# A change to a kernel

A Trainium2 kernel in raw Bass. Each change is traced through the code before it is run; then its result is given, and at the end why.

## The inputs

From the reference program:

~~~python
kernel_name = 'mk_seq_preln_d2_jaxref_r8_d9a99d'
~~~

The reference program's inputs, by name, type and shape:

~~~text
L0_attn_x: float32 [4, 1024, 128]
L0_attn_Wq: float32 [128, 128]
L0_attn_Wk: float32 [128, 128]
L0_attn_Wv: float32 [128, 128]
L0_attn_Wo: float32 [128, 128]
L0_ffn_Wq: float32 [128, 512]
L0_ffn_Wk: float32 [128, 512]
L0_ffn_Wv: float32 [128, 512]
L0_ffn_Wqa: float32 [128, 64]
L0_ffn_Wqb: float32 [64, 512]
L0_ffn_Wka: float32 [128, 64]
L0_ffn_Wkb: float32 [64, 512]
L0_ffn_Wg1a: float32 [128, 16]
L0_ffn_Wg1b: float32 [16, 512]
L0_ffn_bg1: float32 [512]
L0_ffn_Wg2a: float32 [128, 16]
L0_ffn_Wg2b: float32 [16, 512]
L0_ffn_bg2: float32 [512]
L0_ffn_We: float32 [128, 4]
L0_ffn_Wga: float32 [128, 64]
L0_ffn_Wgb: float32 [64, 512]
L0_ffn_norm_w: float32 [64]
L0_ffn_Wo: float32 [512, 128]
L1_attn_Wqkv_w: float32 [128, 384]
L1_attn_Wqkv_b: float32 [384]
L1_attn_out_w: float32 [128, 128]
L1_attn_out_b: float32 [128]
L1_attn_W_static: float32 [16, 8, 8]
L1_attn_Lambda_raw: float32 [16, 8, 8]
L1_attn_Gamma: float32 [16, 8, 8]
L1_attn_gate_w1: float32 [128, 64]
L1_attn_gate_b1: float32 [64]
L1_attn_gate_w2: float32 [64, 16]
L1_attn_gate_b2: float32 [16]
L1_ffn_Wg: float32 [16, 128]
L1_ffn_We_gate: float32 [16, 64, 128]
L1_ffn_We_up: float32 [16, 64, 128]
L1_ffn_We_down: float32 [16, 128, 64]
L1_ffn_Ws_gate: float32 [256, 128]
L1_ffn_Ws_up: float32 [256, 128]
L1_ffn_Ws_down: float32 [128, 256]
L1_ffn_Wsg: float32 [1, 128]
~~~

## The kernel

This version passes the check below. Parts that the changes do not touch are left out, as marked.

~~~python
from contextlib import ExitStack
import numpy as np
import concourse.bass as bass
from concourse import mybir
ALU = mybir.AluOpType
ACT = mybir.ActivationFunctionType
AX = mybir.AxisListType
F32 = mybir.dt.float32
BF16 = mybir.dt.bfloat16
P = 128
BANK = 512
EPS = 1e-5
HEADS, HD = 16, 8
GROUP = 4
GROUPS = HEADS // GROUP
WINDOW = 64
GLA_HEADS, GLA_D = 8, 64
PAIRS = GLA_HEADS // 2
GLA_CHUNK = 64
ROUTES = 4
# ... lines 21 to 25 left out
SPLIT = 3
# ... lines 27 to 31 left out
        self.sem, self.known, self.count, self.at = sem, known, 0, {}
    def up(self, event, by=1):
        self.count += by
        self.at[event] = self.count
        return self.sem
# ... lines 37 to 41 left out
    def wait_ge(self, signal, event):
        value = signal.value(event)
        if value > self.passed.get(signal, 0):
            self.passed[signal] = value
            self.e.wait_ge(signal.sem, value)
def constant_columns():
    r = np.arange(P)[:, None]
    c = np.arange(P)[None, :]
    mid = (r < GLA_CHUNK) * np.ones((1, 1))
    out = {
        "ident": r == c,
        "eps": np.full((P, 1), EPS),
# ... lines 54 to 60 stand in the diff
        "tril": (r <= c) * 1.0,
        "gate_sum": np.concatenate([(r <= c) * 1.0 - mid, 1 - mid, mid], 1) / NORMALIZER,
        "half": np.concatenate([1 - mid, mid], 1) / NORMALIZER,
# ... lines 64 to 72 left out
           for f in range(EXPERTS // 2 + 1)]
    sel[-1] = ((r % n == EXPERTS) & (r < SPLIT * n)) * np.ones((1, P))
# ... lines 75 to 81 stand in the diff
    for half, a in enumerate(range(0, (n + 1) * P, BANK)):
        c = min(a + BANK, (n + 1) * P)
# ... lines 84 to 86 left out
def build(nc, x_in, packed, x_out, place, batches, T, known):
    sizes = {k: a.shape[1] for k, a in packed.items()}
    NT = T // P
# ... lines 90 to 93 left out
    with ctx:
        def sb(name, shape, dt=F32):
            return ctx.enter_context(nc.sbuf_tensor(name, shape, dt))
        def signal(name):
            signals[name] = Signal(ctx.enter_context(nc.semaphore(name)), known and known[name])
            return signals[name]
        pe, dv, ac, gp, sp = (Queue(e) for e in (nc.tensor, nc.vector, nc.scalar, nc.gpsimd, nc.sync))
# ... lines 101 to 104 left out
        def carve(shape, dt=F32):
            n = int(np.prod(shape[1:]))
            words = n if dt == F32 else (n + 1) // 2
            ap = arena[0:shape[0], used[0]:used[0] + words]
            used[0] += words
            assert used[0] <= ARENA, used[0]
            if dt != F32:
                ap = ap.bitcast(dt)
            if len(shape) > 2:
                names = "abcdef"[:len(shape) - 1]
                ap = ap.rearrange(f"p ({' '.join(names)}) -> p {' '.join(names)}", **dict(zip(names, shape[1:])))
            return ap
        def w(name, a=0, b=None):
            layer, first, rows, cols = place[name]
            return regions[REGION_OF[layer]][0:rows, first + a:first + (cols if b is None else b)]
        x = sb("x", [P, TILES, P])
        ring = [ctx.enter_context(nc.psum_tensor(f"ring{i}", [P, 2 * BANK], F32)) for i in range(3)]
        accs = ctx.enter_context(nc.psum_tensor("accs", [P, 2 * BANK], F32))
        acc = [accs[:, i * BANK:(i + 1) * BANK] for i in range(2)]
        stats = sb("stats", [P, NT, 6])
        moments = sb("moments", [P, NT, 2])
# ... lines 126 to 139 stand in the diff
            n = sizes[layer]
            for a in range(0, n, 2048):
                b = min(n, a + 2048)
                nc.sync.dma_start(regions[REGION_OF[layer]][:, a:b], packed[layer][:, a:b]).then_inc(
                    weights_in[layer].up("all", 16), 16)
        def sp_load_x(b):
# ... lines 146 to 158 stand in the diff
        def end_of_stage(name):
            for q in (pe, dv, ac, gp, sp):
                q.e.drain().then_inc(stage_over.up(name), 1)
            for q in (pe, dv, ac, gp, sp):
# ... lines 163 to 169 left out
        def dve_norm_stats(s, b):
            if s == "a":
                dv.wait_ge(x_in_done[b], "all")
# ... lines 173 to 176 left out
        def dve_norm_root(s, b):
            dv.wait_ge(norm_root, (s, b, "root"))
# ... lines 179 to 214 left out
        def pe_norm_turn(s, b, h, ps):
            pe.wait_ge(weights_in["k"], "all")
            for n in range(4 * h, 4 * h + 4):
                pe.wait_ge(xn_made, (s, b, n))
                nc.tensor.transpose(ps[:, (n - 4 * h) * P:(n - 4 * h + 1) * P], xn[n % 4][:, :], ident).then_inc(
                    xn_turned.up((s, b, n)), 1)
        def act_norm_out(s, b, h, ps, out):
            ac.wait_ge(xn_turned, (s, b, 4 * h + 3))
            nc.scalar.activation(out[:, h * BANK:(h + 1) * BANK], ps[:, 0:BANK], ACT.Copy).then_inc(
                xnT_made.up((s, b, h)), 1)
        PARTS = ((0, 0), (0, 1), (0, 2), (1, 0), (1, 1), (2, 0))
        PLACES = {"q": (((0, 3, 1),), ((3, 2, 1),), ((5, 1, 1),)), "k": (((0, 2, 3), (5, 1, 1)), ((1, 2, 3),), ((2, 1, 1),))}
        SCORE = len(PARTS) * HD
# ... lines 228 to 235 stand in the diff
        a_rest = {s: carve([P, T]) for s in "qk"}
        a_values = [carve([P, NT, HEADS, HD + 1]) for i in range(2)]
        a_max = [carve([P, NT, EIGHT]) for i in range(2)]
        a_neg = carve([P, NT, SPLIT * EIGHT], BF16)
# ... lines 240 to 246 stand in the diff
        a_scratch = {s: nc.dram_tensor(f"a_scratch_{s}", (batches, len(PARTS), P, T), BF16, kind="Internal").ap() for s in "qk"}
        a_cleared, a_sums_cleared = signal("a_cleared"), signal("a_sums_cleared")
# ... lines 249 to 252 left out
        a_shift_there = [signal(f"a_shift_there_{i}") for i in range(2)]
        a_valued, a_values_made = signal("a_valued"), signal("a_values_made")
# ... lines 255 to 275 stand in the diff
                if u > 1:
# ... lines 277 to 322 stand in the diff
            half = lambda r, rows: slice(64 * r, 64 * r + rows)
            pair_of = lambda e, i: SIDES * e + i
            both = lambda ap: ap.rearrange("p (r c) -> p r c", r=2)
            def pe_wait_free(item):
                kind, b = item[0], item[1]
                if kind == "turn":
                    pe.wait_ge(xnT_made, (s, b, item[2]))
                elif kind in ("q", "k"):
                    pe.wait_ge(a_rest_made, (kind, b))
                elif kind == "v":
                    pe.wait_ge(a_values_made, (b, item[2]))
                elif kind == "M":
                    pe.wait_ge(a_max_taken, item)
                elif kind == "S":
# ... lines 337 to 342 stand in the diff
                    if item[2] < TILE_PAIRS:
                        pe.wait_ge(a_attT_made, (b, item[2]))
                    if item[2]:
                        pe.wait_ge(a_added, (b, item[2] - 1))
# ... lines 347 to 352 stand in the diff
                            nc.tensor.matmul(ps[half(c, 64), r * BANK:(r + 1) * BANK].rearrange("p (i c) -> p i c", c=P),
                                             ident_bf[2.0 ** 60][half(r, 64), 64 * r:64 * r + 64],
                                             w3[names[c]][half(r, 64), :].unsqueeze(1).to_broadcast([64, SIDES, P]),
                                             start=True, stop=False, skip_group_check=True)
                for item in order:
# ... lines 358 to 365 stand in the diff
                    elif kind in ("q", "k"):
# ... lines 367 to 378 left out
                        mm.then_inc(a_valued.up((b, h)), 1)
# ... lines 380 to 386 stand in the diff
                            for c in range(2):
                                a = n * P + (c - 1) * WINDOW
# ... lines 389 to 403 left out
                    elif kind == "W":
                        _, b, e, m = item
                        qs, ks = a_stacks["q"][b % 2], a_stacks["k"][b % 2]
                        pe.wait_ge(a_shift_there[unit(b, e) % 2], (b, e))
                        masks(ps, ("win_col", "win_col"))
                        for i in range(SIDES):
                            for c in range(2):
                                a = m * P + c * WINDOW
                                cols = min(P, T - a)
                                for r in range(2):
                                    o = r * BANK + i * P
                                    mm = nc.tensor.matmul(ps[half(c, 64), o:o + cols],
                                                          ks[half(r, SHIFT), pair_of(e, i), a:a + WINDOW],
                                                          qs[half(r, SHIFT), pair_of(e, i), a:a + cols], start=False,
                                                          stop=i == SIDES - 1, skip_group_check=True)
                        mm.then_inc(a_key_scored.up(item), 1)
                    elif kind == "V":
                        _, b, e, m = item
# ... lines 422 to 453 stand in the diff
                        if p < TILE_PAIRS:
                            pe.wait_ge(a_att_step, (b, p, "scaled"))
                            for n in range(2):
                                mm = nc.tensor.transpose(ps[:, n * P:(n + 1) * P], a_att[p % 2][:, n * P:(n + 1) * P], ident)
                            mm.then_inc(a_att_turned.up((b, p)), 1)
                        if p:
                            pe.wait_ge(a_attT_made, (b, p - 1))
                            for n in range(2):
                                mm = nc.tensor.matmul(ps[:, BANK + n * P:BANK + (n + 1) * P],
# ... lines 463 to 470 stand in the diff
                    if kind == "norm":
                        dve_norm_stats(s, item[1])
                    elif kind == "root":
# ... lines 474 to 480 stand in the diff
                        dv.wait_ge(a_split, (kind, b, "high"))
# ... lines 482 to 485 left out
                    elif kind == "v":
                        _, b, h = item
                        dv.wait_ge(a_valued, (b, h))
                        if b >= 2:
                            dv.wait_ge(a_weighed, (b - 2, 1, NT - 1))
# ... lines 491 to 493 left out
                    elif kind == "M":
                        _, b, e, n = item
                        u = unit(b, e)
                        dv.wait_ge(a_row_scored, item)
                        if u >= 2:
# ... lines 499 to 507 stand in the diff
                        dv.wait_ge(a_att_step, (b, p, "inv"))
                        if p >= 2:
                            dv.wait_ge(a_att_turned, (b, p - 2))
                        elif b:
                            dv.wait_ge(a_att_turned, (b - 1, TILE_PAIRS - 2 + p))
                        nc.vector.tensor_tensor(at[:, :].rearrange("p (h d) -> p h d", d=HD), view[:, :, 0:HD],
                                                inv[:, :].unsqueeze(2).to_broadcast([P, 2 * HEADS, HD]), ALU.mult).then_inc(
                            a_att_step.up((b, p, "scaled")), 1)
                    elif kind == "tp" and item[2]:
                        _, b, p = item
                        tiles = x[:, b * NT + 2 * (p - 1):b * NT + 2 * p, :].rearrange("p n d -> p (n d)")
                        dv.wait_ge(a_mixed, (b, p - 1))
                        nc.vector.tensor_tensor(tiles, tiles, ps[:, BANK:BANK + 2 * P], ALU.add).then_inc(
                            a_added.up((b, p - 1)), 1)
            def act_program():
                for item in order:
# ... lines 524 to 532 left out
                    elif kind in ("q", "k"):
# ... lines 534 to 537 left out
                        nc.scalar.activation(a_parts[kind][:, 0, :], ps[:, :], ACT.Copy).then_inc(
                            a_split.up((kind, b, "high")), 1)
                    elif kind == "mid":
                        _, b, side = item
# ... lines 542 to 547 stand in the diff
                        ac.wait_ge(a_neg_turned, (b, e))
                        if u >= 2:
                            ac.wait_ge(a_shift_there[u % 2], (b - 1, e))
                        nc.scalar.activation(a_neg_T[u % 2][:, :], ps[0:SPLIT * EIGHT, :], ACT.Copy).then_inc(
                            a_neg_T_made.up((b, e)), 1)
                        ac.wait_ge(a_neg_T_made, (b, e))
                        for r in range(2):
                            for a in range(SPLIT):
                                row = 64 * r + SCORE + a
                                first = (r * SPLIT + a) * SIDES
                                nc.scalar.dma_start(a_stacks["q"][b % 2][row:row + 1, SIDES * e:SIDES * (e + 1), :],
                                                    a_neg_T[u % 2][first:first + SIDES, :]).then_inc(
                                    a_shift_there[u % 2].up((b, e), 16), 16)
                    elif kind == "W":
                        u = step_of(*item[1:4])
                        ac.wait_ge(a_key_scored, item)
                        if u >= 3:
# ... lines 565 to 579 stand in the diff
                        if p >= 2:
                            ac.wait_ge(a_mixed, (b, p - 2))
                        elif b:
                            ac.wait_ge(a_mixed, (b - 1, TILE_PAIRS - 2 + p))
                        nc.scalar.activation(a_attT[p % 2][:, :], ps[:, 0:2 * P], ACT.Copy).then_inc(a_attT_made.up((b, p)), 1)
            def sp_program():
                for item in order:
                    kind = item[0]
                    if kind in ("q", "k"):
                        b = item[1]
                        for a in range(SPLIT):
                            if a < 2:
                                sp.wait_ge(a_split, (kind, b, ("high", "mid")[a]))
                            else:
                                sp.wait_ge(a_low_made, (kind, b))
                            for first, n, apart in PLACES[kind][a]:
                                blocks = a_scratch[kind][b].rearrange("i x t -> x i t")[
# ... lines 597 to 607 stand in the diff
                            nc.sync.dma_start(
                                a_stacks[side][b % 2][half(r, SCORE), SIDES * e:SIDES * (e + 1), :].rearrange("x p t -> x (p t)"),
                                rows[r, e]).then_inc(a_stack_there[b % 2, e].up((b, e), 16), 16)
            def pool_program():
                words = lambda ap: ap.rearrange("p h t -> p (h t)").bitcast(F32)
                for i in range(2):
                    for first in (32, 96):
                        nc.gpsimd.memset(words(a_stacks["k"][i][first:first + 32, :, :]), TWO_ONES).then_inc(
                            a_cleared.up((("shift", i) if first == 96 else ("shift", i, first))), 1)
                        gp.wait_ge(a_cleared, ("shift", i) if first == 96 else ("shift", i, first))
# ... lines 618 to 631 stand in the diff
                    elif kind == "M" and item[3] == NT - 1:
                        _, b, e, n = item
                        u = unit(b, e)
                        part = lambda a: a_neg[:, :, :].rearrange("p n (r a i) -> p n r a i", r=2, a=SPLIT)[:, :, :, a, :]
                        sides = lambda ap: ap.rearrange("p n (r i) -> p n r i", r=2)
                        view, left = sides(a_max[u % 2][:, :, :]), sides(a_neg_rest[:, :, :])
# ... lines 638 to 641 left out
                        nc.gpsimd.tensor_copy(part(0), view).then_inc(step(0), 1)
                        gp.wait_ge(a_neg_step, (b, e, 0))
                        nc.gpsimd.tensor_tensor(left, view, part(0), ALU.subtract).then_inc(step(1), 1)
# ... lines 645 to 648 left out
            def pool_low(side, b):
                gp.wait_ge(a_split, (side, b, "mid"))
# ... lines 651 to 661 left out
        PARTS = ((0, 0), (0, 1), (1, 0), (1, 1), (0, 2), (2, 0))
# ... lines 663 to 708 left out
        KEY_STEPS = [(c, j) for c in range(HALVES) for j in range((c + 1) * BANK // P)]
        def causal_order():
            units = [(b, g) for b in range(batches) for g in range(GROUPS)]
            maxima = lambda u: [("M", *u, n, k) for n in range(NT) for k in range(len(causal_pieces(n)))]
            loads = lambda b, side: [[("L", b, side, i)] for i in range(len(PARTS) // 2)]
# ... lines 714 to 718 left out
            finish = lambda b: [[("att", b, 0)], [("att", b, 1)]] + [
# ... lines 720 to 724 left out
            ahead = []
            for u in range(1, len(units)):
                rows = maxima(units[u])
# ... lines 728 to 731 left out
            lead, taken, done = 14, 0, 0
            ratio = (len(maxima(units[0])) + 1) / (2 * len(KEY_STEPS))
            late = None
            side = [[] for u in units for k in KEY_STEPS]
            for b in range(batches):
                at = b * GROUPS * len(KEY_STEPS)
# ... lines 738 to 755 left out
            for b, g in units:
                for k, (c, j) in enumerate(KEY_STEPS):
# ... lines 758 to 767 left out
                    late = ("V", b, g, c, j)
# ... lines 769 to 771 left out
        def causal():
            s = "c"
            order = causal_order()
            on_ring = ("turn", "q", "k", "gate1", "gate2", "beta", "vT", "v", "M", "S", "W", "att", "tp")
# ... lines 776 to 788 left out
            def pe_wait_free(item):
                kind, b = item[0], item[1]
                if kind == "turn":
                    pe.wait_ge(xnT_made, (s, b, item[2]))
                elif kind in ("q", "k"):
                    pe.wait_ge(c_split, (kind, b, "high"))
                elif kind == "gate1":
                    pe.wait_ge(c_gate_act, (b, "gelu"))
                elif kind == "gate2":
                    pe.wait_ge(c_gate_step, (b, "bias"))
                elif kind == "beta":
                    pe.wait_ge(c_gate_act, (b, "beta"))
                elif kind == "vT":
                    pe.wait_ge(c_vT_made, b)
                elif kind == "v":
                    pe.wait_ge(c_values_made, (b, item[2]))
                elif kind == "M":
                    pe.wait_ge(c_max_taken, item)
                elif kind == "S":
                    pe.wait_ge(c_neg_T_made, item[1:3])
                elif kind == "W":
                    pe.wait_ge(c_weights_made, item)
                elif kind == "att":
                    pe.wait_ge(c_att_step, (b, item[2], "scaled"))
                elif kind == "tp":
                    if item[2] < pairs:
                        pe.wait_ge(c_attT_made, (b, item[2]))
                    if item[2]:
                        pe.wait_ge(c_added, (b, item[2] - 1))
# ... lines 818 to 884 left out
                                    nc.tensor.matmul(o[r][:, width - P:width], w3["half_rows"][half(r, 64), 0:P],
                                                     w3["causal_row"][half(r, 64), 0:P], start=False, stop=False)
                                for r in range(2):
                                    mm = nc.tensor.matmul(o[r][:, width - 64:width], w3["half_rows"][half(r, 64), P:2 * P],
                                                          w3["causal_row"][half(r, 64), P:P + 64], start=False, stop=True)
# ... lines 890 to 910 left out
                                nc.tensor.matmul(ps[:, r * BANK:r * BANK + 64], w3["half_rows"][half(r, 64), 0:P],
                                                 w3["causal_col"][half(r, 64), 0:64], start=False, stop=False)
                            for r in range(2):
                                mm = nc.tensor.matmul(ps[:, r * BANK:r * BANK + P], w3["half_rows"][half(r, 64), P:2 * P],
                                                      w3["causal_col"][half(r, 64), 64:64 + P], start=False, stop=True)
# ... lines 916 to 1381 left out
        up, dn = two([P, BANK]), two([P, BANK])
# ... lines 1383 to 1472 left out
            def pe_wait_free(item):
                kind, t = item[0], item[1]
                if kind == "turn":
                    pe.wait_ge(xnT_made, (s, t, item[2]))
                elif kind == "logits":
                    pe.wait_ge(route_step, ((s, t), "less"))
                elif kind in ("rows_hot", "rows_w"):
                    pe.wait_ge(rows_made, (kind, t))
                elif kind == "low":
                    pe.wait_ge(low_made, item[1:3])
                elif kind == "gate":
                    pe.wait_ge(gate_made, item[1:4])
                elif kind == "z":
                    pe.wait_ge(z_act, (t, "size", 0))
                    pe.wait_ge(z_step, (t, "low", 1))
                elif kind == "mx":
                    pe.wait_ge(mix_made, (t, "tril"))
                    pe.wait_ge(hot_b_made, t)
                elif kind == "vk":
                    pe.wait_ge(v_made, (t, 0))
                    pe.wait_ge(k2_step, (t, "less"))
                elif kind == "sum":
                    pe.wait_ge(sum_exp, (t, item[2], "decay"))
                elif kind == "qk1":
                    pe.wait_ge(qk_decayed, (t, "k1"))
                elif kind == "qk2":
                    pe.wait_ge(qk_decayed, (t, "k2"))
                elif kind == "kt":
                    pe.wait_ge(k_nat_made, (t, 1))
                elif kind == "sc":
                    pe.wait_ge(gla_masked, (t, item[2]))
                elif kind == "kv":
                    pe.wait_ge(state_step, (t, "state", item[2]))
                elif kind == "fin":
                    if t < TILES:
                        pe.wait_ge(squared, (t, "log"))
                    if t:
                        pe.wait_ge(gla_added, t - 1)
# ... lines 1511 to 2008 left out
        def moe():
# ... lines 2010 to 2019 left out
            def pe_wait_free(item):
                kind, b = item[0:2]
                if kind == "turn":
                    pe.wait_ge(xnT_made, (s, b, item[2]))
                elif kind == "logits":
                    pe.wait_ge(route_step, ((s, b), "less"))
                    pe.wait_ge(shared_gate, b)
                elif kind == "rows":
                    pe.wait_ge(moe_rows_made, b)
                elif kind == "hidden":
                    pe.wait_ge(hidden_step, (item, "up"))
            def pe_program():
# ... lines 2032 to 2045 left out
                for item in order:
# ... lines 2047 to 2067 left out
                    elif kind == "hidden":
                        _, b, h, f = item
                        cols = slice(h * BANK, (h + 1) * BANK)
# ... lines 2071 to 2080 left out
                        nc.tensor.matmul(spread[:, :], w3["moe_bcast"][:, e * P:(e + 1) * P], moe_T[b % 2][:, cols],
                                         start=True, stop=True).then_inc(hidden_mm.up((item, "spread")), 1)
# ... lines 2083 to 2114 left out
                nc.vector.tensor_tensor(hot, hot, moe_hot[:, 1, :, :], ALU.add).then_inc(step("both"), 1)
# ... lines 2116 to 2158 left out
            def dve_add(item):
                _, b, h, f = item
                tiles = slice(b * NT + 4 * h, b * NT + 4 * h + 4)
# ... lines 2162 to 2164 left out
            def act_program():
                for item in order:
# ... lines 2167 to 2183 left out
                    elif kind == "rows":
# ... lines 2185 to 2188 left out
                        nc.scalar.activation(moe_T[b % 2][:, :], ps[:, :], ACT.Copy).then_inc(moe_rows_made.up(b), 1)
                    elif kind == "hidden":
                        i = index[item]
                        ac.wait_ge(hidden_mm, (item, "gate"))
                        if i >= 2:
                            ac.wait_ge(hidden_step, (items[i - 2], "weighed"))
                        nc.scalar.activation(act[i % 2][:, :], ps[:, 0:BANK], ACT.Silu).then_inc(silu_made.up(item), 1)
            def pool_program():
                nc.gpsimd.memset(keep16[:, :, :], 1.0).then_inc(moe_cleared.up("ones"), 1)
                nc.gpsimd.memset(moe_rows[:, :, :], 0.0).then_inc(moe_cleared.up("rows"), 1)
                gp.wait_ge(moe_cleared, "ones")
                nc.gpsimd.memset(keep16[:, :, 0:1], 0.0).then_inc(moe_cleared.up("all"), 1)
            def sp_program():
                for item in items:
                    _, b, h, f = item
                    if f == MOE_TILES - 1:
                        tiles = slice(b * NT + 4 * h, b * NT + 4 * h + 4)
                        sp.wait_ge(moe_added, (b, h))
                        nc.sync.dma_start(out_dram[:, tiles, :], x[:, tiles, :]).then_inc(stored.up("all", 16), 16)
            pe_program()
            dve_program()
# ... lines 2210 to 2224 stand in the diff
        gla()
        end_of_stage("b")
        sp_load("d")
# ... lines 2228 to 2230 left out
        sp.wait_ge(stored, "all")
    return {name: dict(s.at) for name, s in signals.items()}
# ... lines 2233 to 2239 stand in the diff
    for name, a in parts.items():
        layer, first, rows, cols = place[name]
        out[layer][:rows, first:first + cols] = a
    return out, place
def weight_columns(i):
    rows = lambda a: a.reshape(-1, P, a.shape[1]).transpose(1, 0, 2).reshape(P, -1)
# ... lines 2246 to 2257 left out
    first = np.zeros((P, 2 * P), np.float32)
    second = np.zeros((P, 2 * BANK), np.float32)
# ... lines 2260 to 2292 left out
def kernel(**inputs):
# ... lines 2294 to 2297 left out
    packed, place = pack({**constant_columns(), **weight_columns(i)})
    B, T = x.shape[0:2]
# ... lines 2300 to 2305 left out
~~~

## The check

Each version is built for the chip and then run in the instruction-level simulator with its race detector on. The run must end, and the outputs must be finite and agree with the reference within bounds. A version can fail by a data race, a semaphore race, a deadlock, NaN or inf, wrong values, a read of memory that it has not written, or a refusal by the build. The simulator fills memory that was never written with NaN and refuses most reads of bytes that still belong to an earlier tile.

## Change 1, to the kernel above

~~~diff
--- before.py
+++ after.py
@@ -54,7 +54,6 @@
         "win_row": ~((c > r % 64) & (c <= r % 64 + WINDOW)) * -(2.0 ** 60),
         "win_first": ~((c >= WINDOW) & (c <= r % 64 + WINDOW)) * -(2.0 ** 60),
         "win_col": ~((c >= r % 64) & (c < r % 64 + WINDOW)) * -(2.0 ** 60),
-        "pick": (r == 32 * (c // 9) + c % 9)[:, 0:4 * 9] * 1.0,
         "half_rows": np.concatenate([r % 64 == c, r % 64 + 64 == c], 1) * 100.0,
         "causal_row": np.concatenate([c > r % 64, c[:, 64:] > r % 64 + 64], 1) * -100.0,
         "causal_col": np.concatenate([r % 64 > c[:, :64], r % 64 + 64 > c], 1) * -100.0,
@@ -75,7 +74,8 @@
     out["moe_bcast"] = np.concatenate(sel, 1)
     return {k: np.asarray(v, np.float32) for k, v in out.items()}
 REGION_OF = {"k": "constants", "a": "small", "b": "large", "c": "small", "d": "large"}
-BF_CONSTANTS = ("win_row", "win_first", "win_col", "half_rows", "causal_row", "causal_col", "route_bcast", "moe_bcast")
+BF_EARLY = ("win_row", "win_first", "win_col")
+BF_LATE = ("half_rows", "causal_row", "causal_col", "route_bcast", "moe_bcast")
 ARENA = 40500
 def causal_pieces(n):
     out = []
@@ -126,14 +126,14 @@
         rstd = sb("rstd", [P, 4, NT])
         xn = [sb(f"xn{i}", [P, P]) for i in range(4)]
         xnT_0 = sb("xnT0", [P, T])
-        w3 = {n: sb(f"bf_{n}", [P, place[n][3]], BF16) for n in BF_CONSTANTS}
+        w3 = {n: sb(f"bf_{n}", [P, place[n][3]], BF16) for n in BF_EARLY + BF_LATE}
         ident = w("ident")
         ident_bf = {v: sb(f"ident_{i}", [P, P], BF16) for i, v in enumerate((1.0, 2.0 ** 60))}
         x_dram = x_in.rearrange("b (n p) d -> p (b n) d", p=P)
         out_dram = x_out.rearrange("b (n p) d -> p (b n) d", p=P)
         scratch = {s: nc.dram_tensor(f"scratch_{s}", (batches, SPLIT, P, T), BF16, kind="Internal").ap() for s in "qk"}
         whole = {s: nc.dram_tensor(f"whole_{s}", (batches, P, T), F32, kind="Internal").ap() for s in "qk"}
-        weights_in = {k: signal(f"weights_in_{k}") for k in "kasbcd"}
+        weights_in = {k: signal(f"weights_in_{k}") for k in "kastbcd"}
         x_in_done = [signal(f"x_in_{b}") for b in range(batches)]
         constants_made = signal("constants_made")
         def sp_load(layer):
@@ -146,13 +146,24 @@
             for n in range(0, NT, 4):
                 tiles = slice(b * NT + n, b * NT + n + 4)
                 nc.sync.dma_start(x[:, tiles, :], x_dram[:, tiles, :]).then_inc(x_in_done[b].up("all", 16), 16)
-        def act_constants(staged):
+        def sp_load_constants_early(staged):
+            nc.sync.dma_start(staged[:, 0:sizes["s"]], packed["s"]).then_inc(weights_in["s"].up("all", 16), 16)
+        def sp_load_constants_late(staged):
+            nc.sync.dma_start(staged[:, sizes["s"]:sizes["s"] + sizes["t"]], packed["t"]).then_inc(
+                weights_in["t"].up("all", 16), 16)
+        def act_constants_early(staged):
             ac.wait_ge(weights_in["k"], "all")
             for v, t in ident_bf.items():
                 nc.scalar.activation(t[:, :], ident, ACT.Copy, scale=v).then_inc(constants_made.up(v), 1)
             ac.wait_ge(weights_in["s"], "all")
-            for n in BF_CONSTANTS:
+            for n in BF_EARLY:
                 first = place[n][1]
+                nc.scalar.activation(w3[n][:, :], staged[:, first:first + place[n][3]], ACT.Copy).then_inc(
+                    constants_made.up("early"), 1)
+        def act_constants_late(staged):
+            ac.wait_ge(weights_in["t"], "all")
+            for n in BF_LATE:
+                first = sizes["s"] + place[n][1]
                 nc.scalar.activation(w3[n][:, :], staged[:, first:first + place[n][3]], ACT.Copy).then_inc(
                     constants_made.up("all"), 1)
         stage_over = signal("stage_over")
@@ -228,8 +239,6 @@
         SHIFT = SCORE + SPLIT
         EIGHT = HEADS // 2
         SIDES = EIGHT // 2
-        CHUNK = 2 * P
-        CHUNKS = T // CHUNK
         TILE_PAIRS = NT // 2
         a_stacks = {s: [carve([P, HEADS // 2, T], BF16) for i in range(2)] for s in "qk"}
         a_parts = {s: carve([P, SPLIT, T], BF16) for s in "qk"}
@@ -240,7 +249,8 @@
         a_neg_rest = carve([P, NT, EIGHT])
         a_neg_T = [carve([SPLIT * EIGHT, T], BF16) for i in range(2)]
         a_probs = [carve([P, 2 * BANK]) for i in range(3)]
-        o_T = carve([P, GROUPS, 2 * (T + WINDOW)])
+        o_T = carve([P, GROUPS, T])
+        a_odd = carve([P, 2, T + WINDOW])
         a_att = [carve([P, 2 * P]) for i in range(2)]
         a_attT = [carve([P, 2 * P]) for i in range(2)]
         a_inv = [carve([P, 2 * HEADS]) for i in range(2)]
@@ -255,21 +265,21 @@
         a_row_scored, a_max_taken, a_neg_step = signal("a_row_scored"), signal("a_max_taken"), signal("a_neg_step")
         a_neg_turned, a_neg_T_made = signal("a_neg_turned"), signal("a_neg_T_made")
         a_key_scored, a_weights_made, a_weighed = signal("a_key_scored"), signal("a_weights_made"), signal("a_weighed")
-        a_copied, a_turned, a_att_step = signal("a_copied"), signal("a_turned"), signal("a_att_step")
+        a_odd_copied = signal("a_odd_copied")
+        a_summed, a_turned, a_att_step = signal("a_summed"), signal("a_turned"), signal("a_att_step")
         a_att_turned, a_attT_made, a_mixed, a_added = (signal("a_att_turned"), signal("a_attT_made"), signal("a_mixed"),
                                                        signal("a_added"))
         def window_order():
             units = [(b, e) for b in range(batches) for e in range(2)]
             maxima = lambda u: [("M", *u, n) for n in range(NT)]
-            finish = lambda b: [[("att", b, 0)], [("att", b, 1)]] + [
-                [("tp", b, p)] + ([("att", b, p + 2)] if p + 2 < TILE_PAIRS else []) for p in range(TILE_PAIRS + 1)]
-            project = lambda b: [[("norm", b)], [("root", b), ("turn", b, 0)], [("turn", b, 1)], [("q", b)],
-                                 [("mid", b, "q"), ("k", b)], [("mid", b, "k")]]
+            project = lambda b: [[("norm", b)], [("root", b), ("tiles", b, 0)], [("turn", b, 0), ("tiles", b, 1)],
+                                 [("turn", b, 1)], [("q", b)], [("mid", b, "q"), ("k", b)], [("mid", b, "k")]]
             loads = lambda b, e: [("L", b, "q", e), ("L", b, "k", e)]
-            values = lambda b: [[("v", b, 0)], [("v", b, 1)]]
             flat = lambda steps: [i for step in steps for i in step]
-            order = (flat(project(0)) + loads(0, 0) + loads(0, 1) + flat(values(0)) + flat(project(1)) + loads(1, 0)
-                     + loads(1, 1) + maxima(units[0]) + [("S", *units[0])])
+            second, rows = project(1), maxima(units[0])
+            order = (flat(project(0)) + loads(0, 0) + loads(0, 1) + [("late",), ("v", 0, 0), ("v", 0, 1)] + flat(second[:4])
+                     + rows[0:4] + second[4] + rows[4:6] + second[5] + rows[6:] + [("S", *units[0])] + second[6]
+                     + loads(1, 0) + loads(1, 1))
             ahead = []
             for u in range(1, len(units)):
                 rows = maxima(units[u])
@@ -277,46 +287,47 @@
                     rows.insert(2, ("S", *units[u - 1]))
                 ahead += rows
             ahead.append(("S", *units[-1]))
-            side = [[] for k in range(2 * batches * NT)]
+            steps = 2 * batches * NT
+            side = [[] for k in range(steps + NT)]
             for b in range(batches):
                 at = 2 * b * NT
-                if b:
-                    for i, items in enumerate(finish(b - 1)):
-                        side[at + i] += items
                 if b + 1 < batches:
-                    if b:
-                        for i, items in enumerate(project(b + 1)):
-                            side[at - NT + i] += items
-                        side[at - 2] += loads(b + 1, 0)
-                        side[at + 1] += loads(b + 1, 1)
-                    for i, items in enumerate(values(b + 1)):
-                        side[at + 1 + i] += items
-            lead, taken, done = 12, 0, 0
+                    side[at + 1].append(("v", b + 1, 0))
+                    side[at + 2].append(("v", b + 1, 1))
+                if b + 2 < batches:
+                    for i, items in enumerate(project(b + 2)):
+                        side[at + 3 + i] += items
+                    side[at + NT + 2] += loads(b + 2, 0)
+                    side[at + 2 * NT + 1] += loads(b + 2, 1)
+                for p in range(TILE_PAIRS):
+                    side[at + NT + 2 * p + 3].append(("att", b, p))
+                    side[at + NT + 2 * p + 4].append(("tp", b, p))
+                side[at + 2 * NT + 3].append(("tp", b, TILE_PAIRS))
+            lead, taken, done = 4, 0, 0
             ratio = (NT + 1) / NT
             late = None
             for b, e in units:
                 for m in range(NT):
                     order.append(("W", b, e, m))
                     done += 1
-                    while taken < len(ahead) and taken < (done + lead - NT) * ratio:
+                    while taken < len(ahead) and taken < (done + lead) * ratio:
                         order.append(ahead[taken])
                         taken += 1
                     if late:
-                        order.append(late)
-                        if late[3] % 2:
-                            order.append(("C", *late[1:3], late[3] // 2))
+                        order += [late, ("D", *late[1:])]
                     late = ("V", b, e, m)
-                    order += side[(2 * b + e) * NT + m]
-            order += [late, ("C", *late[1:3], late[3] // 2)]
-            return order + [i for step in finish(batches - 1) for i in step]
+                    order += side[done - 1]
+            return order + [late, ("D", *late[1:])] + flat(side[steps:])
         def window():
             s = "a"
             order = window_order()
-            on_ring = ("turn", "q", "k", "v", "M", "S", "W", "att", "tp")
+            flat = lambda ap: ap.rearrange("p g t -> p (g t)")
+            on_ring = ("turn", "q", "k", "v", "M", "S", "W", "V", "att", "tp")
+            slots = [*ring, accs]
             slot = {}
             for item in order:
                 if item[0] in on_ring:
-                    slot[item] = ring[len(slot) % 3]
+                    slot[item] = slots[len(slot) % len(slots)]
             unit = lambda b, e: 2 * b + e
             step_of = lambda b, e, m: unit(b, e) * NT + m
             step_at = lambda i: (i // NT // 2, i // NT % 2, i % NT)
@@ -337,6 +348,8 @@
                     pe.wait_ge(a_neg_T_made, item[1:3])
                 elif kind == "W":
                     pe.wait_ge(a_weights_made, item)
+                elif kind == "V":
+                    pe.wait_ge(a_summed, step_of(*item[1:4]))
                 elif kind == "att":
                     pe.wait_ge(a_att_step, (b, item[2], "scaled"))
                 elif kind == "tp":
@@ -347,6 +360,7 @@
             def pe_program():
                 taken = []
                 pe.wait_ge(weights_in[s], "all")
+                pe.wait_ge(a_sums_cleared, "all")
                 def masks(ps, names):
                     for c in range(2):
                         for r in range(2):
@@ -358,8 +372,8 @@
                     kind = item[0]
                     ps = slot.get(item)
                     if ps is not None:
-                        if len(taken) >= 3:
-                            pe_wait_free(taken[-3])
+                        if len(taken) >= len(slots):
+                            pe_wait_free(taken[-len(slots)])
                         taken.append(item)
                     if kind == "turn":
                         pe_norm_turn(s, item[1], item[2], ps)
@@ -380,7 +394,7 @@
                     elif kind == "M":
                         _, b, e, n = item
                         qs, ks = a_stacks["q"][b % 2], a_stacks["k"][b % 2]
-                        pe.wait_ge(constants_made, "all")
+                        pe.wait_ge(constants_made, "early")
                         pe.wait_ge(a_stack_there[b % 2, e], (b, e))
                         masks(ps, ("win_first" if n == 0 else "win_row", "win_row"))
                         for i in range(SIDES):
@@ -422,32 +436,25 @@
                         u = step_of(b, e, m)
                         pe.wait_ge(a_weights_made, ("W", b, e, m))
                         pe.wait_ge(a_values_made, (b, m // 4))
-                        pe.wait_ge(a_sums_cleared, "all")
-                        if m % 2 == 0 and u:
-                            pe.wait_ge(a_copied, u // 2 - 1)
                         for r in range(2):
                             for i in range(SIDES):
                                 for c in range(2):
                                     cols = min(P, T - m * P - c * WINDOW)
-                                    o = r * CHUNK + (m % 2) * P
+                                    o = c * BANK + r * P
                                     mm = nc.tensor.matmul(
-                                        acc[c][32 * i:32 * i + HD + 1, o:o + cols],
+                                        ps[32 * i:32 * i + HD + 1, o:o + cols],
                                         a_values[b % 2][half(c, 64), m, 2 * pair_of(e, i) + r, :],
                                         a_probs[u % 3][half(c, 64), r * BANK + i * P:r * BANK + i * P + cols],
                                         start=True, stop=True, skip_group_check=True)
                         mm.then_inc(a_weighed.up((b, e, m)), 1)
                     elif kind == "att":
                         _, b, p = item
-                        pe.wait_ge(a_cleared, "between")
                         for e in range(2):
-                            pe.wait_ge(a_copied, unit(b, e) * CHUNKS + p)
+                            pe.wait_ge(a_summed, step_of(b, e, 2 * p + 1))
                         for n in (2 * p, 2 * p + 1):
                             for g in range(GROUPS):
-                                o = ((n % 2) * GROUPS + g) * SIDES * (HD + 1)
-                                for k in range(2):
-                                    mm = nc.tensor.matmul(ps[:, o:o + SIDES * (HD + 1)],
-                                                          o_T[:, g, k * T + n * P:k * T + (n + 1) * P], w("pick"),
-                                                          start=k == 0, stop=k == 1)
+                                o = (n % 2) * BANK + g * P
+                                mm = nc.tensor.transpose(ps[:, o:o + P], o_T[:, g, n * P:(n + 1) * P], ident)
                         mm.then_inc(a_turned.up((b, p)), 1)
                     elif kind == "tp":
                         _, b, p = item
@@ -463,8 +470,8 @@
                                                       a_attT[(p - 1) % 2][:, n * P:(n + 1) * P], w("a_wo"), start=True, stop=True)
                             mm.then_inc(a_mixed.up((b, p - 1)), 1)
             def dve_program():
-                for i in range(2):
-                    nc.vector.memset(acc[i][:, :], 0.0).then_inc(a_sums_cleared.up("all"), 1)
+                for ps in slots:
+                    nc.vector.memset(ps[:, :], 0.0).then_inc(a_sums_cleared.up("all"), 1)
                 for item in order:
                     kind = item[0]
                     ps = slot.get(item)
@@ -474,7 +481,7 @@
                         if item[1]:
                             dv.wait_ge(xn_made, (s, item[1] - 1, NT - 1))
                         dve_norm_root(s, item[1])
-                    elif kind == "turn" and item[1] == 0:
+                    elif kind == "tiles" and item[1] == 0:
                         dve_norm_tiles(s, 0, item[2])
                     elif kind in ("q", "k"):
                         b = item[1]
@@ -499,9 +506,20 @@
                             dv.wait_ge(a_neg_step, (b - 1, e, 1))
                         nc.vector.tensor_reduce(a_max[u % 2][:, n, :], ps[:, :].rearrange("p (h c) -> p h c", c=P), AX.X,
                                                 ALU.max, negate=True).then_inc(a_max_taken.up(item), 1)
+                    elif kind == "D":
+                        _, b, e, m = item
+                        u = step_of(b, e, m)
+                        even = both(slot["V", b, e, m][:, 0:2 * P])
+                        dv.wait_ge(a_odd_copied, u)
+                        dv.wait_ge(constants_made, "all")
+                        dv.wait_ge(a_cleared, "first")
+                        if b:
+                            dv.wait_ge(a_turned, (b - 1, m // 2))
+                        nc.vector.tensor_tensor(o_T[:, 2 * e:2 * e + 2, m * P:(m + 1) * P], even, a_odd[:, :, m * P:(m + 1) * P],
+                                                ALU.add).then_inc(a_summed.up(u), 1)
                     elif kind == "att":
                         _, b, p = item
-                        view = ps[:, 0:2 * HEADS * (HD + 1)].rearrange("p (h c) -> p h c", c=HD + 1)
+                        view = ps[:, :].rearrange("p (h c) -> p h c", c=32)
                         inv, at = a_inv[p % 2], a_att[p % 2]
                         dv.wait_ge(a_turned, (b, p))
                         nc.vector.reciprocal(inv[:, :], view[:, :, HD]).then_inc(a_att_step.up((b, p, "inv")), 1)
@@ -542,6 +560,8 @@
                         ac.wait_ge(a_rest_made, (side, b))
                         nc.scalar.activation(a_parts[side][:, 1, :], a_rest[side][:, :], ACT.Copy).then_inc(
                             a_split.up((side, b, "mid")), 1)
+                    elif kind == "late":
+                        act_constants_late(flat(o_T))
                     elif kind == "S":
                         _, b, e = item
                         u = unit(b, e)
@@ -565,15 +585,17 @@
                             ac.wait_ge(a_weighed, step_at(u - 3))
                         nc.scalar.activation(a_probs[u % 3][:, :], ps[:, :], ACT.Exp, scale=ATT_SCALE).then_inc(
                             a_weights_made.up(item), 1)
-                    elif kind == "C":
-                        _, b, e, k = item
-                        ac.wait_ge(a_weighed, (b, e, 2 * k + 1))
-                        ac.wait_ge(a_cleared, "between")
-                        if b:
-                            ac.wait_ge(a_turned, (b - 1, min(k + 1, TILE_PAIRS - 1)))
-                        o = o_T[:, 2 * e:2 * e + 2, :].rearrange("p r (c q) -> p c r q", c=2)[:, :, :, k * CHUNK:(k + 1) * CHUNK]
-                        nc.scalar.activation(o, accs[:, :].rearrange("p (c r q) -> p c r q", c=2, r=2), ACT.Copy).then_inc(
-                            a_copied.up(unit(b, e) * CHUNKS + k), 1)
+                    elif kind == "D":
+                        _, b, e, m = item
+                        u = step_of(b, e, m)
+                        cols = min(P, T - m * P - WINDOW)
+                        first = m * P + WINDOW
+                        ac.wait_ge(a_weighed, (b, e, m))
+                        if u >= NT:
+                            ac.wait_ge(a_summed, min(u - NT + 1, u - m - 1))
+                        nc.scalar.activation(a_odd[:, :, first:first + cols],
+                                             both(slot["V", b, e, m][:, BANK:BANK + 2 * P])[:, :, 0:cols],
+                                             ACT.Copy).then_inc(a_odd_copied.up(u), 1)
                     elif kind == "tp" and item[2] < TILE_PAIRS:
                         _, b, p = item
                         ac.wait_ge(a_att_turned, (b, p))
@@ -597,11 +619,19 @@
                                     :, first:first + (n - 1) * apart + 1:apart, :]
                                 nc.sync.dma_start(blocks, a_parts[kind][:, a, :].unsqueeze(1).to_broadcast([P, n, T])).then_inc(
                                     a_scratch_there[kind].up(b, 16), 16)
+                    elif kind == "late":
+                        sp_load_constants_late(flat(o_T))
+                    elif kind == "turn" and item[1:] == (1, 0):
+                        for b in range(2, batches):
+                            sp_load_x(b)
+                        sp_load("b")
                     elif kind == "L":
                         _, b, side, e = item
                         sp.wait_ge(a_cleared, ("shift", b % 2))
                         if b >= 2:
                             sp.wait_ge(a_key_scored, ("W", b - 2, e, NT - 1))
+                        elif b:
+                            sp.wait_ge(a_shift_there[0], (0, 0))
                         sp.wait_ge(a_scratch_there[side], b)
                         rows = a_scratch[side][b].rearrange("i (d r e p) t -> r e (i d) (p t)", r=2, e=2, d=HD)
                         for r in range(2):
@@ -618,14 +648,14 @@
                     nc.gpsimd.memset(a_values[i][:, :, :, HD:HD + 1], 1.0).then_inc(a_cleared.up(("ones", i)), 1)
                     gp.wait_ge(a_cleared, ("ones", i))
                     if i == 0:
+                        nc.gpsimd.memset(a_odd[:, :, 0:WINDOW], 0.0).then_inc(a_cleared.up("first"), 1)
+                        gp.wait_ge(a_cleared, "first")
                         for side in "qk":
                             pool_low(side, 0)
                             gp.wait_ge(a_low_made, (side, 0))
-                gp.wait_ge(constants_made, "all")
-                nc.gpsimd.memset(o_T[:, :, T:T + WINDOW], 0.0).then_inc(a_cleared.up("between"), 1)
                 for item in order:
                     kind = item[0]
-                    if kind == "turn" and item[1]:
+                    if kind == "tiles" and item[1]:
                         pool_norm_tiles(s, item[1], item[2])
                     elif kind == "mid" and item[1]:
                         pool_low(item[2], item[1])
@@ -2210,15 +2240,13 @@
             act_program()
             pool_program()
             sp_program()
-        staged = o_T[:, :, :].rearrange("p g t -> p (g t)")[:, 0:sizes["s"]]
+        staged = o_T[:, :, :].rearrange("p g t -> p (g t)")
         sp_load_x(0)
         sp_load("k")
         sp_load("a")
-        nc.sync.dma_start(staged, packed["s"]).then_inc(weights_in["s"].up("all", 16), 16)
-        for b in range(1, batches):
-            sp_load_x(b)
-        sp_load("b")
-        act_constants(staged)
+        sp_load_constants_early(staged)
+        sp_load_x(1)
+        act_constants_early(staged)
         window()
         end_of_stage("a")
         sp_load("c")
@@ -2233,7 +2261,7 @@
 def pack(parts):
     place, width = {}, {}
     for name, a in parts.items():
-        layer = "s" if name in BF_CONSTANTS else name[0] if name[1] == "_" else "k"
+        layer = "s" if name in BF_EARLY else "t" if name in BF_LATE else name[0] if name[1] == "_" else "k"
         place[name] = (layer, width.get(layer, 0), a.shape[0], a.shape[1])
         width[layer] = width.get(layer, 0) + a.shape[1]
     out = {layer: np.zeros((P, n), np.float32) for layer, n in width.items()}
~~~

### Trace

**Step 1. Inventory.**
- Constants: "pick" goes. `BF_CONSTANTS` splits into `BF_EARLY` (layer "s") and `BF_LATE` (layer "t"), with a new semaphore `weights_in["t"]`.
- Staging: early and late constant DMAs and ACT copies, all through flat `o_T`.
- Buffers: `o_T` shrinks to [P, 4, T], and `a_odd` [P, 2, T+64] is new.
- Signals: `a_odd_copied` and `a_summed` replace `a_copied`.
- Order: new items "tiles", "late" and "D"; "C" goes; `lead` is 4; the side table is rewritten.
- Slots: four (`ring` plus `accs`), and "V" becomes a slot item.
- PE: V writes its slot; att uses transposes.
- DVE: four memsets, D adds, att view with stride 32.
- ACT: late constants and the D copy.
- SP: late load, x and "b" loads moved, an L wait.
- Pool: clears `a_odd[:, :, 0:64]`.
- `pack` follows the split.

**Step 2. Sizes.** "q" fills `ps[:, :]`, 1024 columns, so T=1024, NT=8 and TILE_PAIRS=4. The arena changes from 4·2·1088=8704 words to 4096+2176=6272, so it shrinks. Early constants take 3·128=384 columns. The late ones begin at column 384 and hold 256+192+192 plus the two broadcasts, whose widths are left out; the limit is 4096.

**Step 3. Can D overwrite staged constants?** `constants_made` counts two identities, three early and five late: "early" is 5, "all" is 10. The SP late load writes columns from 384, disjoint from the early reads. DVE D executes `dv.wait_ge(constants_made, "all")` before it writes `o_T`. PE M waits for "early", which covers the identities and all three window masks; W follows M on PE. The late constants shown are used after `end_of_stage`. Ordered.

**Step 4. Does splitting "tiles" from "turn" deadlock?** `project` gives norm; root, tiles0; turn0, tiles1; turn1; q; mid q, k; mid k. Tiles1 needs xn buffers released by turn0, earlier in order. Batch 0 runs on DVE and later batches on Pool, as in the handlers. In the prologue SP sits in q(1) until mid q; M rows and S(0,0) between them need only the (0,0) stacks already issued. SP reaches x loads at turn(1,0), before norm(2) at side[3]. No cycle.

**Step 5. Loads against maxima and W.** L(b+2,0) is at done=16b+11 and W(b,0,7) at 16b+8. L(b+2,1) is at 16b+18 and W(b,1,7) at 16b+16. The first M(b+2,0) needs (done+4)·9/8 above about 18b+26, near done 16b+20, so its load precedes it. S(u) has index about 9u+1 and enters near done 8u−3, before W(u,0) at 8u+1. The last S also precedes its W.

**Step 6. New L wait.** For b=1, SP waits for `a_shift_there[0]` at 6·16=96. S(0,0) is earlier in order and does not need L(1). Can unit 2's increments meet that wait? ACT waits for the same 96 before S(1,0) issues DMAs, so every increment counted is unit 0's.

**Step 7. V banks and reuse.** V writes `o = c * BANK + r * P`: row half 0 goes to bank 0 and half 1 to bank 1. The Trainium skill's PSUM page forbids different row tiles in one bank together; here they are in different banks. Each matmul has start=True on fresh columns. ACT reads bank 1 after `a_weighed`, DVE reads bank 0 after `a_odd_copied`, and PE reuses the slot after `a_summed`, which covers both readers.

**Step 8. a_odd arithmetic.** m=0: ACT writes 64..191, and D reads 0..127, with 0..63 zeroed and guarded by `a_cleared "first"`. m=1: ACT writes 192..319, and D reads 128..255. m=7: cols=64, writes 960..1023, D reads 896..1023. All were written.
Reuse at u=8, m=0: columns 64..191 were read by D(0) and D(1), and the wait is min(1,7)=1. At u=15, m=7: columns 960..1023 were read by D(7), and the wait is min(8,7)=7. Middle u=11: the wait is 4 and the readers are D(3) and D(4). Exact.

**Step 9. Rows 9..31 of each quadrant.** V writes nine rows per quadrant, yet D reads all 128. Unwritten? `for ps in slots` memsets every slot, and PE waits for all four. Stale? They may hold mask products near −2^120. The add gives −2^121, finite. Transposing puts these rows in columns 9..31 of each 32, which the view skips.
Does it feed back? V's m=3, e=1 step at done 13 can inherit att(b,0)'s slot, and so can the next batch's first V. Only groups 0 and 1 lie in columns 0..255, refreshed once per batch, so growth is at most a doubling per batch. Reaching 2^128 needs about eight batches; `L0_attn_x` has four.

**Step 10. att and o_T reuse.** D for step j enters at done j+2. att(b,p) enters at 16b+2p+12 and needs D of step 16b+8+2p+1, at 16b+2p+11: just earlier. For the last batch att(3) lies in the tail, after the final D. D(b+1,0,6) at 16b+24 waits for `a_turned (b,3)` from 16b+18. Groups g=2e+r and columns 32i+d give the former head order. The largest side index, 16(B−1)+19, is below 16B+8.

**Step 11. tp, v and operands.** tp(b,p) follows att(b,p) by one step, and tp(b,4) follows tp(b,3). v(b+1,0) at done 16b+2 needs V of step 16b−1, at 16b+1, and comes before project(b+2). D on DVE takes one PSUM and one SBUF input with matching [P,2,128] shapes. ACT's `[:, :, 0:cols]` matches its output. Pool touches only SBUF.

**Step 12. Slot release.** Every release comes from an item at or before the point where PE needs it: V by its adjacent D, tp by both halves, and W by the exponent, which besides its own scores waits only for V(u−3). ACT D waits only for its own V and for earlier sums. No cycle appears.

**Step 13. Weighing.** Unseen lines could still name "pick", `CHUNK` or the old `o_T` width in the causal stage; nothing printed shows it. The causal stage also receives `accs` with finite leftovers. The riskiest new access is ACT rewriting `a_odd` across units, closed by `ac.wait_ge(a_summed, min(u - NT + 1, u - m - 1))`. The forecast is a pass.

Verdict before the run: it passes the check (chance of passing: 82 in 100).

### Result

The version passed the check. It also gave the right result on a Trainium2 chip.

## Why change 1 passed

A near version failed with a data race:

~~~text
PsumBankConflict: PSUM bank conflict (core 0): PE WRITE(accs) and the earlier DVE READ(accs) both use PSUM bank 6, partitions 0-31, and nothing orders them: the earlier instruction is DVE instruction #72 and engine PE is only synchronized with DVE instructions through #71.
Prior Instruction I-4441 : DVE TensorTensor wait:S[a_cleared]>=4 out=[dt.float32@arena_set+28192:[[40500, 128], [1024, 2], [1, 128]]] in=[dt.float32@accs_set:[[1024, 128], [1, 256]], dt.float32@arena_set+32288:[[40500, 128], [1088, 2], [1, 128]]] op=AluOpType.add  update:S[a_summed]++1
[cut]
~~~

From that version to this one (the hunks that bear on the fault; 2 others are left out):

~~~diff
--- before.py
+++ after.py
@@ -323,9 +323,10 @@
             order = window_order()
             flat = lambda ap: ap.rearrange("p g t -> p (g t)")
-            on_ring = ("turn", "q", "k", "v", "M", "S", "W", "att", "tp")
+            on_ring = ("turn", "q", "k", "v", "M", "S", "W", "V", "att", "tp")
+            slots = [*ring, accs]
             slot = {}
             for item in order:
                 if item[0] in on_ring:
-                    slot[item] = ring[len(slot) % 3]
+                    slot[item] = slots[len(slot) % len(slots)]
             unit = lambda b, e: 2 * b + e
             step_of = lambda b, e, m: unit(b, e) * NT + m
@@ -348,4 +349,6 @@
                 elif kind == "W":
                     pe.wait_ge(a_weights_made, item)
+                elif kind == "V":
+                    pe.wait_ge(a_summed, step_of(*item[1:4]))
                 elif kind == "att":
                     pe.wait_ge(a_att_step, (b, item[2], "scaled"))
@@ -369,6 +373,6 @@
                     ps = slot.get(item)
                     if ps is not None:
-                        if len(taken) >= 3:
-                            pe_wait_free(taken[-3])
+                        if len(taken) >= len(slots):
+                            pe_wait_free(taken[-len(slots)])
                         taken.append(item)
                     if kind == "turn":
@@ -433,14 +437,11 @@
                         pe.wait_ge(a_weights_made, ("W", b, e, m))
                         pe.wait_ge(a_values_made, (b, m // 4))
-                        pe.wait_ge(a_sums_cleared, "all")
-                        if u >= 2:
-                            pe.wait_ge(a_summed, u - 2)
                         for r in range(2):
                             for i in range(SIDES):
                                 for c in range(2):
                                     cols = min(P, T - m * P - c * WINDOW)
-                                    o = (m % 2) * 2 * P + r * P
+                                    o = c * BANK + r * P
                                     mm = nc.tensor.matmul(
-                                        acc[c][32 * i:32 * i + HD + 1, o:o + cols],
+                                        ps[32 * i:32 * i + HD + 1, o:o + cols],
                                         a_values[b % 2][half(c, 64), m, 2 * pair_of(e, i) + r, :],
                                         a_probs[u % 3][half(c, 64), r * BANK + i * P:r * BANK + i * P + cols],
@@ -509,5 +510,5 @@
                         _, b, e, m = item
                         u = step_of(b, e, m)
-                        even = acc[0].rearrange("p (k r q) -> p k r q", k=2, r=2)[:, m % 2, :, :]
+                        even = both(slot["V", b, e, m][:, 0:2 * P])
                         dv.wait_ge(a_odd_copied, u)
                         dv.wait_ge(constants_made, "all")
@@ -594,5 +595,5 @@
                             ac.wait_ge(a_summed, min(u - NT + 1, u - m - 1))
                         nc.scalar.activation(a_odd[:, :, first:first + cols],
-                                             acc[1].rearrange("p (k r q) -> p k r q", k=2, r=2)[:, m % 2, :, 0:cols],
+                                             both(slot["V", b, e, m][:, BANK:BANK + 2 * P])[:, :, 0:cols],
                                              ACT.Copy).then_inc(a_odd_copied.up(u), 1)
                     elif kind == "tp" and item[2] < TILE_PAIRS:
~~~

The easiest place to break is PSUM reuse between PE's V matmuls and the DVE add in "D".

In the near version V wrote `acc[c][32 * i:32 * i + HD + 1, o:o + cols]` with `o = (m % 2) * 2 * P + r * P`. Two successive steps therefore used different columns of the same two banks. V's only wait on the sums was `if u >= 2: pe.wait_ge(a_summed, u - 2)`, so V(u) could write while D(u-1) was still reading.

The message shows this: DVE #72, the add updating `a_summed`, reads 256 columns from the start of `accs`. PE is synchronized only through #71. The output and input offsets match D for b=0, e=0, m=0, so the PE write is likely V for m=1, which had no sum wait at all.

Now V takes a whole two-bank tile, `slots[len(slot) % len(slots)]`. Adjacent steps often get different tiles, but when exactly three other slot items lie between two V's they get the same one, so the rotation alone does not separate them. Before a tile returns, `pe_wait_free(taken[-len(slots)])` reaches `pe.wait_ge(a_summed, step_of(*item[1:4]))`. D waits for `a_odd_copied`, so that one wait covers ACT's read too.

The PSUM skill page gives the rule: order accesses by bank and quadrant, not by address. The message applies the same rule.

The trace in hindsight. Step 7 decided it: a whole slot per V, released by `a_summed`.

One false step. Step 4 says of q(1) and mid q, "M rows and S(0,0) between them". Only `rows[4:6]` lies there; S(0,0) follows mid q and precedes mid k. The absence of a cycle stands.

Step 9 only estimated the growth, and step 2 left the broadcast widths open. The pass settles both for this input: no overflow appeared and the staged constants fitted. It also settles step 13's doubt about left-out uses of "pick" or `CHUNK`. Step 12 asserted the slot releases without running positions; the completed run supports it. Larger batch counts are not run.

To carry over. When PSUM outputs alternate between columns of one bank, check that each engine's last read of the bank is waited for before the next write, because disjoint columns do not separate them. When such outputs join a slot rotation, check that the release wait covers every reader of that slot.
